# A change to a kernel

A Trainium2 kernel in Tile. Each change is traced through the code before it is run; then its result is given, and at the end why.

## The kernel

This version passes the check below. Lines that stand in the diff are not repeated here, as marked.

~~~python
from contextlib import ExitStack
import concourse.bass as bass
import concourse.tile as tile
from concourse import mybir
from concourse.bass import ts
from concourse.masks import make_identity
from concourse._compat import with_exitstack
F32 = mybir.dt.float32
AF = mybir.ActivationFunctionType
ALU = mybir.AluOpType
AX = mybir.AxisListType
PSUM = bass.MemoryType.PSUM
P = 128
LOWEST = -3.4028234663852886e38
@with_exitstack
def kernel_body(
    ctx: ExitStack,
    tc: tile.TileContext,
    x: bass.AP,
    local_qkv_w: bass.AP,
    sparse_qkv_w: bass.AP,
    memory_bank: bass.AP,
    memory_proj_w: bass.AP,
    mem_out_w: bass.AP,
    mem_out_b: bass.AP,
    pred_in_w: bass.AP,
    pred_in_b: bass.AP,
    pred1_w: bass.AP,
    pred1_b: bass.AP,
    pred2_w: bass.AP,
    pred2_b: bass.AP,
    warboss_w: bass.AP,
    warboss_b: bass.AP,
    ffn_w1: bass.AP,
    ffn_b1: bass.AP,
    ffn_w2: bass.AP,
    ffn_b2: bass.AP,
    out: bass.AP,
):
    nc = tc.nc
    B, S, D = x.shape
    HD = local_qkv_w.shape[1] // 3
    M = memory_bank.shape[0]
    W = ffn_w1.shape[1]
    assert HD == P and D % P == 0 and S % 512 == 0
    NT = S // P
    NP = NT // 2
    NG = NT // 4
    T = 2 * P
    ND = D // P
    NW = W // P
    WC = 2
    NWC = NW // WC
    KTOP = max(1, int(S * 0.1))
    ROUNDS = (KTOP + 7) // 8
    SCALE = HD ** (-0.5)
    EPS = 1e-05
    LOCAL, SPARSE = 0, 1
# ... lines 59 to 67 stand in the diff
            self.engine = engine
        def __getattr__(self, name):
            made = getattr(self.engine, name)
            def issue(*args, **kwargs):
                r = made(*args, **kwargs)
                before = last.get(self.engine)
                if before is not None:
                    tc.add_manual_dep(
                        r.ins,
                        before,
                        mybir.DependencyInfo(
                            mybir.DependencyClass.NoSync, mybir.DependencyReason.DATA
                        ),
                        reason="in_order",
                    )
                last[self.engine] = r.ins.name
                return r
            return issue
# ... lines 86 to 93 stand in the diff
        clock["pe"] += columns
        while rounds and clock["dve"] < clock["pe"]:
            cost = next(rounds[0], None)
            if cost is None:
                rounds.pop(0)
            else:
                clock["dve"] = max(clock["dve"], clock["pe"] - 1600) + cost
    def on(engine, columns):
        clock[engine] = max(clock[engine], clock["pe"]) + columns
    def after(engine, more=SLACK):
        return clock[engine] + more
    def is_ready(c):
        return c[0]() if callable(c[0]) else c[0] <= clock["pe"]
    def run(until):
        while not until():
            for c in chains:
                if is_ready(c):
                    due = next(c[1], None)
                    if due is None:
                        chains.remove(c)
                    else:
                        c[0] = due
                    break
            else:
                columns = next(filler, None) if may_fill() else None
                if columns is not None:
# ... lines 120 to 126 stand in the diff
        chains.append([due, generator])
    def matmul(out, lhsT, rhs, start, stop, columns):
        pe.matmul(out, lhsT, rhs, start=start, stop=stop)
        tick(columns)
    def transpose(out, in_, ident):
        pe.transpose(out, in_, ident)
        tick(P // 2)
    def accumulate(ps, lhs, rhs, columns):
        n = len(lhs)
        for c in range(n):
            matmul(ps, lhs[c], rhs[c], c == 0, c == n - 1, columns)
# ... lines 138 to 160 stand in the diff
        pool.dma_start(out=t, in_=v)
        return t
    NB = NW + 5
    brow = sb.tile([NB, P], F32, tag="tmp", name="brow", bufs=3)
    at = 0
    for v in (ffn_b1, mem_out_b, pred_in_b, pred1_b, pred2_b):
        n = v.shape[0] // P
        pool.dma_start(out=brow[at : at + n, :], in_=v.rearrange("(c p) -> c p", p=P))
        at += n
# ... lines 170 to 189 stand in the diff
    bankT = const.tile([P, M], F32, tag="bankT", name="bankT")
    bank_mo = const.tile([M, HD], F32, tag="bank_mo", name="bank_mo")
    B_MO, B_PI, B_P1, B_P2 = NW, NW + 1, NW + 2, NW + 4
    def bcol(c):
        return biasT[:, c : c + 1]
    def turn_constants():
        pt = ring("pt_b", (P, 4, P))
        transpose(pt[:, 0, :NB], brow, ident[:NB, :NB])
        transpose(pt[:, 1, :M], bank, ident[:M, :M])
        act.copy(biasT, pt[:, 0, :NB])
        copy(bankT, pt[:, 1, :M], 300)
        yield after("act")
        pt = ring("pt_bm", (P, P))
        matmul(pt[:M, :], bankT, w_mo[:, 1, :], True, True, HD)
        copy(bank_mo, pt[:M, :], 200)
        done.add("constants")
    done = set()
    stats = {}
    xnT = {}
    qT = {}
    kT = {}
    vv = {}
    def needs(*keys):
        return lambda: all(k in done for k in keys)
    def ln_stats(b, j, t):
        if j == 0:
            mv = small.tile([P, NT, 2], F32, tag="mv", name=f"mv_{b}")
            rs = small.tile([P, NT], F32, tag="rs", name=f"rs_{b}")
            stats[b] = (mv, rs)
        st = small.tile([P, 6], F32, tag="st", name=f"st_{b}_{j}")
        dve.bn_stats(out=st, in_=t)
        dve.bn_aggr(out=stats[b][0][:, j, :], in_=st)
        on("dve", 540)
    def ln_rstd(b, j0, j1):
        mv, rs = stats[b]
        n = j1 - j0
        ve = small.tile([P, NT], F32, tag="ve", name=f"ve_{b}_{j0}")
        sd = small.tile([P, NT], F32, tag="sd", name=f"sd_{b}_{j0}")
        y = rs[:, j0:j1]
        dve.tensor_scalar_add(ve[:, :n], mv[:, j0:j1, 1], EPS)
        act.activation(sd[:, :n], ve[:, :n], AF.Sqrt)
        dve.reciprocal(y, sd[:, :n])
        dve.tensor_mul(sd[:, :n], y, y)
        dve.tensor_mul(sd[:, :n], sd[:, :n], ve[:, :n])
        dve.tensor_scalar(sd[:, :n], sd[:, :n], -0.5, 1.5, ALU.mult, ALU.add)
        dve.tensor_mul(y, y, sd[:, :n])
        on("dve", 1800)
    def ln_apply(b, j, t):
        mv, rs = stats[b]
        dve.tensor_scalar(t, t, mv[:, j, 0:1], rs[:, j : j + 1], ALU.subtract, ALU.mult)
        on("dve", 330)
        return after("dve")
    def turn_tokens(b, j, t):
        g = j // 4
        if j % 4 == 0:
            xnT[b, g] = sb.tile([P, ND, 512], F32, tag="xnT", name=f"xnT_{b}_{g}", bufs=3)
        pt = ring(f"ptx_{b}_{j}", (P, ND, P))
        for c in range(ND):
# ... lines 248 to 266 stand in the diff
        for j in range(2):
# ... lines 268 to 274 stand in the diff
    def pair_xnT(b, p):
        return [xnT[b, p // 2][:, c, ts(p % 2, T)] for c in range(ND)]
    def project_q(b, p):
        qT[b, p] = sb.tile([P, 2, T], F32, tag="qT", name=f"qT_{b}_{p}", bufs=2)
# ... lines 279 to 352 stand in the diff
    heads = {}
    def scores(b, i, h, s):
        for c in range(S // 512):
            ps = ring(f"sc_{b}_{i}_{h}_{c}", (P, 512))
            matmul(
                ps, qT[b, i // 2][:, h, ts(i % 2, P)], kT[b][:, h, ts(c, 512)], True, True, 512
            )
            copy(s[:, ts(c, 512)], ps, 360)
    def normalize(e, total, name):
        r = small.tile([P, 1], F32, tag="r", name=f"r_{name}", bufs=4)
        dve.reciprocal(r, total)
        on("dve", 100)
        yield after("dve", 100)
        act.activation(e, e, AF.Copy, scale=r)
        on("act", 690)
# ... lines 368 to 373 stand in the diff
            for k in range(4):
                transpose(pt[:, k, :], e[:, ts(4 * c + k, P)], ident)
            copy(probsT[b, i // 2, h][:, ts(c, 4), ts(i % 2, P)], pt, 360)
            yield clock["pe"] + 300
        done.add(("pT", b, i, h))
    def attend(b, p, h):
        ps = ring(f"pa_{b}_{p}_{h}", (P, T))
        accumulate(
            ps,
            [vv[b][:, k, h, :] for k in range(NT)],
            [probsT[b, p, h][:, k, :] for k in range(NT)],
            T,
        )
        o = sb.tile([P, T], F32, tag=f"head{h}", name=f"head_{b}_{p}_{h}")
        copy(o, ps, 220)
# ... lines 389 to 396 stand in the diff
        yield after("act")
        nm = small.tile([P, 1], F32, tag="nm", name=f"nml_{b}_{i}", bufs=4)
        dve.tensor_reduce(nm, e, AX.X, ALU.max, negate=True)
        on("dve", 740)
        yield after("dve", 100)
        total = small.tile([P, 1], F32, tag="total", name=f"totl_{b}_{i}", bufs=4)
        act.activation(e, e, AF.Exp, bias=nm, accum_out=total)
        on("act", 780)
        yield after("act", 100)
# ... lines 406 to 412 stand in the diff
    def sparse_scores(b, i):
        s = sb.tile([P, S], F32, tag="s", name=f"s_{b}_{i}", bufs=2)
        scores(b, i, SPARSE, s)
        return s
    def sparse_select(b, i, s, o):
        ROUND = 1552
        top = small.tile([P, 8], F32, tag="top", name=f"top_{b}_{i}_0", bufs=4)
        dve.max(out=top, in_=s)
        nm = small.tile([P, 1], F32, tag="nm", name=f"nms_{b}_{i}", bufs=4)
        dve.tensor_scalar_mul(nm, top[:, 0:1], -1.0)
        yield ROUND // 2
        o["nm"] = nm
        left = sb.tile([P, S], F32, tag="left", name=f"left_{b}_{i}")
        for r in range(1, ROUNDS):
            dve.match_replace(
                out=left, in_to_replace=top, in_values=s if r == 1 else left, imm_value=LOWEST
            )
            top = small.tile([P, 8], F32, tag="top", name=f"top_{b}_{i}_{r}", bufs=4)
            dve.max(out=top, in_=left)
            yield ROUND
        while "e" not in o:
            yield 100
        e = o["e"]
        last_one = KTOP - 1 - 8 * (ROUNDS - 1)
        total = small.tile([P, 1], F32, tag="total", name=f"tots_{b}_{i}", bufs=4)
        dve.scalar_tensor_tensor(
            out=e,
            in0=s,
            scalar=top[:, last_one : last_one + 1],
            in1=e,
            op0=ALU.is_ge,
            op1=ALU.mult,
            accum_out=total,
        )
# ... lines 447 to 460 stand in the diff
        act.activation(e, s, AF.Exp, bias=o["nm"])
# ... lines 462 to 480 stand in the diff
        ps = ring(f"pms_{n}", (P, 2, M))
        for j in range(2):
            matmul(ps[:, j, :], xp[:, ts(j, P)], bankT, True, True, M)
        e = small.tile([P, 2, M], F32, tag="em", name=f"em_{n}", bufs=1)
        copy(e, ps, 150)
        yield after("act")
        nm = small.tile([P, 2], F32, tag="nmm", name=f"nmm_{n}")
        dve.tensor_reduce(nm, e, AX.X, ALU.max, negate=True)
        on("dve", 150)
        yield after("dve", 100)
        total = small.tile([P, 2], F32, tag="totm", name=f"totm_{n}")
        for j in range(2):
            act.activation(
                e[:, j, :], e[:, j, :], AF.Exp, bias=nm[:, j : j + 1],
                accum_out=total[:, j : j + 1],
            )
            on("act", 230)
        yield after("act", 200)
        r = small.tile([P, 2], F32, tag="rm", name=f"rm_{n}")
        dve.reciprocal(r, total)
        for j in range(2):
            dve.tensor_scalar_mul(e[:, j, :], e[:, j, :], r[:, j : j + 1])
        on("dve", 300)
        yield after("dve")
        pt = ring(f"ptm_{n}", (P, 2, P))
        for j in range(2):
            transpose(pt[:M, j, :], e[:, j, :], ident)
        eT = tmp(f"emT_{n}")
        copy(eT[:M, :], pt[:M].rearrange("p j t -> p (j t)"), 220)
        yield after("act")
        ps = ring(f"pmo_{n}", (P, T))
        accumulate(ps, [w_mo[:, 0, :], bank_mo[:M, :]], [xp, eT[:M, :]], T)
        o = sb.tile([P, T], F32, tag="head2", name=f"head_{n}_2")
        act.activation(o, ps, AF.Identity, bias=bcol(B_MO))
# ... lines 515 to 524 stand in the diff
        yield after("act")
        ps = ring(f"pp1_{n}", (P, 2, T))
        for c in range(2):
            matmul(ps[:, c, :], w_p1[:, 0, ts(c, P)], hi, True, True, T)
        hs = [tmp(f"h1_{n}_{c}") for c in range(2)]
        for c in range(2):
            act.activation(hs[c], ps[:, c, :], AF.Gelu, bias=bcol(B_P1 + c))
            on("act", 600)
        yield after("act")
        ps = ring(f"pp2_{n}", (P, T))
        accumulate(ps, [w_p2[:, c, :] for c in range(2)], hs, T)
        o = sb.tile([P, T], F32, tag="head3", name=f"head_{n}_3")
        act.activation(o, ps, AF.Identity, bias=bcol(B_P2))
        on("act", 260)
# ... lines 539 to 597 stand in the diff
            for j in four:
                ln_stats(0, j, first_x[j])
            ln_rstd(0, 4 * g, 4 * g + 4)
            due = [ln_apply(0, j, first_x[j]) for j in four]
            for j in four:
# ... lines 603 to 619 stand in the diff
        now = begin + n * STEP
        run(lambda: clock["pe"] >= now)
        start(local(b, i))
        if i == 0:
            start(project_values(b), now + 1000)
            if b + 1 < B:
                start(prepare_stats(b + 1), now + 2000)
        if i == 4 and b + 1 < B:
            start(prepare_tokens(b + 1))
        if i % 2:
            if i + 1 < NT:
                def next_q(b=b, p=p):
                    project_q(b, p + 1)
# ... lines 633 to 641 stand in the diff
        if n + 1 < B * NT:
            start(sparse(*divmod(n + 1, NT)), now + int(0.6 * STEP))
    run(needs(("out", B - 1, NP - 1)))
_INS = [
    'L0_attn_x', 'L0_attn_local_qkv_w', 'L0_attn_sparse_qkv_w', 'L0_attn_memory_bank',
    'L0_attn_memory_proj_w', 'L0_attn_mem_out_w', 'L0_attn_mem_out_b', 'L0_attn_pred_in_w',
    'L0_attn_pred_in_b', 'L0_attn_pred1_w', 'L0_attn_pred1_b', 'L0_attn_pred2_w',
    'L0_attn_pred2_b', 'L0_attn_warboss_w', 'L0_attn_warboss_b', 'L0_ffn_w1', 'L0_ffn_b1',
    'L0_ffn_w2', 'L0_ffn_b2',
]
_OUTS = [((8, 1024, 512), 'float32')]
def kernel(**inputs):
    import numpy as _np
    import concourse.bacc as _bacc
    import concourse.tile as _tile
    from concourse import mybir as _mybir
    from concourse.bass_utils import run_bass_kernel_spmd as _run
    nc = _bacc.Bacc("TRN2", target_bir_lowering=False, num_devices=1)
    arrays, args = {}, []
    for name in _INS:
        a = _np.ascontiguousarray(inputs[name])
        arrays[f"in_{name}_dram"] = a
        args.append(nc.dram_tensor(f"in_{name}_dram", a.shape, _mybir.dt.from_np(a.dtype), kind="ExternalInput").ap())
    for i, (shape, dtype) in enumerate(_OUTS):
        dt = _mybir.dt.from_np(_np.dtype(dtype))
        args.append(nc.dram_tensor(f"out_{i}_dram", shape, dt, kind="ExternalOutput").ap())
    with _tile.TileContext(nc) as tc:
        kernel_body(tc, *args)
    r = _run(nc, [arrays], core_ids=[0])
    got = tuple(r.results[0][f"out_{i}_dram"] for i in range(len(_OUTS)))
    return got[0]
~~~

## The check

Each version is built for the chip and then run in the instruction-level simulator with its race detector on. The run must end, and the outputs must be finite and agree with the reference within bounds. A version can fail by a data race, a semaphore race, a deadlock, NaN or inf, wrong values, a read of memory that it has not written, or a refusal by the build. The simulator fills memory that was never written with NaN and refuses most reads of bytes that still belong to an earlier tile. Tile gives a tile its slot at its first write; tiles of one tag take their slots in the order in which the code first writes them, while other ready work may be reordered; a deadlock over slots is found when the kernel is built.

## Change 1, to the kernel above

~~~diff
--- before.py
+++ after.py
@@ -59,9 +59,9 @@
     const = ctx.enter_context(tc.tile_pool(name="const", bufs=1))
     sb = ctx.enter_context(tc.tile_pool(name="sb", bufs=1))
     small = ctx.enter_context(tc.tile_pool(name="small", bufs=2))
+    dram = ctx.enter_context(tc.tile_pool(name="dram", bufs=1, space=bass.MemoryType.DRAM))
     ps_r = ctx.enter_context(tc.tile_pool(name="ps_r", bufs=4, space=PSUM))
-    ps_up = ctx.enter_context(tc.tile_pool(name="ps_up", bufs=2, space=PSUM))
-    ps_f = ctx.enter_context(tc.tile_pool(name="ps_f", bufs=1, space=PSUM))
+    ps_f = ctx.enter_context(tc.tile_pool(name="ps_f", bufs=4, space=PSUM))
     last = {}
     class InOrder:
         def __init__(self, engine):
@@ -86,8 +86,9 @@
     pe, act, dve, pool, sp = (
         InOrder(e) for e in (nc.tensor, nc.scalar, nc.vector, nc.gpsimd, nc.sync)
     )
-    clock = {"pe": 0, "act": 0, "dve": 0}
+    clock = {"pe": 0, "act": 0, "dve": 0, "pool": 0}
     SLACK = 400
+    stuck = [0]
     rounds = []
     chains = []
     def tick(columns):
@@ -120,7 +121,10 @@
                     tick(columns)
                 else:
                     times = [c[0] for c in chains if not callable(c[0])]
-                    if not times and not rounds and not any(map(is_ready, chains)):
+                    if times or rounds or any(map(is_ready, chains)):
+                        stuck[0] = 0
+                    stuck[0] += 1
+                    if stuck[0] > 100:
                         raise RuntimeError("nothing is due")
                     tick(max(1, min(times + [clock["pe"] + 200]) - clock["pe"]))
     def start(generator, due=0):
@@ -138,23 +142,52 @@
     def copy(out, ps, columns):
         act.copy(out, ps)
         on("act", columns)
+    def on_pool(op, out, in0, in1):
+        getattr(pool, op)(out, in0, in1)
+        n = 1
+        for d in out.shape[1:]:
+            n *= d
+        on("pool", 60 + int(1.42 * n))
     def ring(name, shape):
         return ps_r.tile(list(shape), F32, tag="r", name=name)
     ident = const.tile([P, P], F32, tag="ident", name="ident")
     make_identity(nc, ident)
-    def load_x(name, b, j):
-        t = sb.tile([P, D], F32, tag="x", name=f"{name}_{b}_{j}", bufs=4)
+    def load_x(name, b, j, tag="x"):
+        t = sb.tile([P, D], F32, tag=tag, name=f"{name}_{b}_{j}", bufs=1 if tag == "x" else 2)
         sp.dma_start(out=t, in_=x[b, ts(j, P), :])
         return t
-    first_x = [load_x("xl", 0, j) for j in range(4)]
-    w_qkv = const.tile([P, ND, 2, 3 * HD], F32, tag="w_qkv", name="w_qkv")
-    for h, w in ((SPARSE, sparse_qkv_w), (LOCAL, local_qkv_w)):
-        sp.dma_start(out=w_qkv[:, :, h, :], in_=w.rearrange("(c p) n -> p c n", p=P))
+    lent = [0]
+    def can_borrow(n):
+        return lambda: lent[0] + n <= 2
+    def borrow(name, *parts):
+        lent[0] += 1
+        t = sb.tile([P, ND, 2 * HD], F32, tag="ws", name=name, bufs=2)
+        at = 0
+        for w in parts:
+            v = w.rearrange("(c p) n -> p c n", p=P)
+            if v.shape[1] == ND:
+                sp.dma_start(out=t[:, :, at : at + v.shape[2]], in_=v)
+                at += v.shape[2]
+            else:
+                t = t.rearrange("p c n -> p (c n)").rearrange("p (c n) -> p c n", n=v.shape[2])
+                sp.dma_start(out=t, in_=v)
+        return t
+    def give_back(n=1):
+        lent[0] -= n
+    qkv = (local_qkv_w, sparse_qkv_w)
+    AHEAD = 8000
+    def borrow_qkv(name, which):
+        return borrow(name, *[w[:, which * HD : (which + 1) * HD] for w in qkv])
+    first_x = [load_x("xl", 0, j, ("o", "xr")[j // 2]) for j in range(4)]
+    first_k = borrow_qkv("wk_0", 1)
+    for h in range(2):
         t = sb.tile([P, 2, D], F32, tag="s", name=f"xl_0_{h}", bufs=2)
         for k in range(2):
-            j = len(first_x)
-            sp.dma_start(out=t[:, k], in_=x[0, ts(j, P), :])
+            sp.dma_start(out=t[:, k], in_=x[0, ts(4 + 2 * h + k, P), :])
             first_x.append(t[:, k])
+    w_q = const.tile([P, ND, 2, HD], F32, tag="w_q", name="w_q")
+    for h in range(2):
+        sp.dma_start(out=w_q[:, :, h, :], in_=qkv[h][:, :HD].rearrange("(c p) n -> p c n", p=P))
     def load_const(name, ap):
         v = ap.rearrange("(c p) n -> p c n", p=P)
         t = const.tile([P, v.shape[1], v.shape[2]], F32, tag=name, name=name)
@@ -170,20 +203,10 @@
     bank = const.tile([M, HD], F32, tag="bank", name="bank")
     pool.dma_start(out=bank, in_=memory_bank)
     w_mo = load_const("w_mo", mem_out_w)
-    w1 = const.tile([P, ND, W], F32, tag="w1", name="w1")
-    w1v = ffn_w1.rearrange("(c p) n -> p c n", p=P)
-    w2 = const.tile([P, NW, D], F32, tag="w2", name="w2")
-    w2v = ffn_w2.rearrange("(c p) n -> p c n", p=P)
-    for c in range(4):
-        pool.dma_start(out=w1[:, :, ts(c, W // 4)], in_=w1v[:, :, ts(c, W // 4)])
-        pool.dma_start(out=w2[:, ts(c, NW // 4), :], in_=w2v[:, ts(c, NW // 4), :])
     b2 = const.tile([P, D], F32, tag="b2", name="b2")
     pool.dma_start(out=b2, in_=ffn_b2.partition_broadcast(P))
-    w_mp = load_const("w_mp", memory_proj_w)
-    w_pi = load_const("w_pi", pred_in_w)
     w_p1 = load_const("w_p1", pred1_w)
     w_p2 = load_const("w_p2", pred2_w)
-    w_wb = load_const("w_wb", warboss_w)
     wb = const.tile([P, D], F32, tag="wb", name="wb")
     pool.dma_start(out=wb, in_=warboss_b.partition_broadcast(P))
     biasT = const.tile([P, NB], F32, tag="biasT", name="biasT")
@@ -248,19 +271,19 @@
             transpose(pt[:, c, :], t[:, ts(c, P)], ident)
         copy(xnT[b, g][:, :, ts(j % 4, P)], pt, 360)
         done.add(("xnT", b, j))
-    def project_k(b, g, h):
+    def project_k(b, g, h, w):
         if b not in kT:
             kT[b] = sb.tile([P, 2, S], F32, tag="kT", name=f"kT_{b}")
         ps = ring(f"pk_{b}_{g}_{h}", (P, 512))
         accumulate(
             ps,
-            [w_qkv[:, c, h, HD : 2 * HD] for c in range(ND)],
+            [w[:, c, ts(h, HD)] for c in range(ND)],
             [xnT[b, g][:, c, :] for c in range(ND)],
             512,
         )
         copy(kT[b][:, h, ts(g, 512)], ps, 360)
         done.add(("k", b, g, h))
-    def project_v(b, q):
+    def project_v(b, q, w):
         if q == 0:
             vv[b] = sb.tile([P, NT, 2, HD], F32, tag="v", name=f"v_{b}")
         ps = ring(f"pv_{b}_{q}", (P, 2, 2, HD))
@@ -268,7 +291,7 @@
             accumulate(
                 ps[:, j],
                 [xnT[b, q // 2][:, c, ts(2 * (q % 2) + j, P)] for c in range(ND)],
-                [w_qkv[:, c, :, 2 * HD :] for c in range(ND)],
+                [w[:, c, :] for c in range(ND)],
                 2 * HD,
             )
         copy(vv[b][:, ts(q, 2)], ps, 360)
@@ -279,74 +302,193 @@
         ps = ring(f"pq_{b}_{p}", (P, 2, T))
         for h in range(2):
             accumulate(
-                ps[:, h, :], [w_qkv[:, c, h, :HD] for c in range(ND)], pair_xnT(b, p), T
+                ps[:, h, :], [w_q[:, c, h, :] for c in range(ND)], pair_xnT(b, p), T
             )
         act.activation(qT[b, p], ps, AF.Copy, scale=SCALE)
         on("act", 360)
         done.add(("q", b, p))
+    H = D // 2
+    GROUPS = B * NG
+    def plan():
+        LAG = 3
+        for g in range(GROUPS):
+            for k in range(NWC):
+                yield "up", g, k
+                if k >= LAG:
+                    yield "down", 2 * g, k - LAG
+            for k in range(NWC - LAG, NWC):
+                yield "down", 2 * g, k
+            for k in range(NWC):
+                yield "down", 2 * g + 1, k
+    order_of_chunks = list(plan())
+    w_dram = {
+        (kind, k): dram.tile([P, 7, H], F32, tag=f"{kind}_{k}", name=f"w_{kind}_{k}_dram")
+        for kind in ("up", "down")
+        for k in range(NWC)
+    }
+    w_tiles = {}
+    w1v = ffn_w1.rearrange("(h c p) (u k n) -> p h c u k n", h=2, p=P, u=2, n=P)
+    w2v = ffn_w2.rearrange("(h k p) n -> p h k n", h=2, p=P)
+    def halves(ap):
+        return ap.rearrange("p (c n) -> p c n", c=2)
+    def load_chunk(at):
+        if at >= len(order_of_chunks):
+            return
+        kind, n, k = order_of_chunks[at]
+        w = sb.tile([P, 7, H], F32, tag="w", name=f"w_{kind}_{n}_{k}", bufs=4)
+        w_tiles[kind, n, k] = w
+        if n:
+            sp.dma_start(out=w, in_=w_dram[kind, k])
+            return
+        extra = sb.tile([P, H], F32, tag="tmp", name=f"x_{kind}_{k}", bufs=3)
+        if kind == "up":
+            for slot, u, h in ((0, 0, 0), (1, 0, 1), (4, 1, 1)):
+                sp.dma_start(out=halves(w[:, slot]), in_=w1v[:, h, :, u, k])
+            sp.dma_start(out=halves(extra), in_=w1v[:, 0, :, 1, k])
+            on_pool("tensor_add", w[:, 5], extra, w[:, 4])
+            on_pool("tensor_sub", w[:, 2], w[:, 5], w[:, 0])
+            on_pool("tensor_sub", w[:, 3], w[:, 0], extra)
+            on_pool("tensor_sub", w[:, 6], w[:, 1], w[:, 2])
+        else:
+            for slot, h, d in ((0, 0, 0), (1, 1, 0), (6, 1, 1)):
+                sp.dma_start(out=w[:, slot], in_=w2v[:, h, k, ts(d, H)])
+            sp.dma_start(out=extra, in_=w2v[:, 0, k, H:])
+            on_pool("tensor_sub", w[:, 5], extra, w[:, 0])
+            on_pool("tensor_sub", w[:, 2], w[:, 6], w[:, 5])
+            on_pool("tensor_sub", w[:, 3], w[:, 6], extra)
+            on_pool("tensor_sub", w[:, 4], w[:, 1], w[:, 2])
+        sp.dma_start(out=w_dram[kind, k], in_=w)
+    def twice(ap):
+        return ap.unsqueeze(1).to_broadcast([P, 2, H])
+    def add_products(m):
+        on_pool("tensor_add", m[:, 1:3], m[:, 1:3], twice(m[:, 0]))
+        on_pool("tensor_add", m[:, 3:7:3], m[:, 3:7:3], twice(m[:, 2]))
+        on_pool("tensor_add", m[:, 6], m[:, 6], m[:, 5])
+        on_pool("tensor_add", m[:, 4:6], m[:, 4:6], twice(m[:, 3]))
     gate = {}
-    at_pair = [0, 0]
+    tokens = {}
+    hidden = {}
+    operands = {}
+    wants = [lambda: True]
     def may_fill():
-        b, p = at_pair
-        return b == B or needs("constants", ("xnT", b, 2 * p), ("xnT", b, 2 * p + 1))()
+        return wants[0]()
+    def token_sums(g):
+        b, q = divmod(g, NG)
+        if g:
+            yield needs(("up", g - 1), *[("xnT", b, 4 * q + j) for j in range(4)])
+            yield after("act", 0)
+        t = sb.tile([P, 4, 2, T], F32, tag="t", name=f"t_{g}")
+        xs = xnT[b, q]
+        b11, b12, b21, b22 = (xs[:, ts(h, 2), ts(j, T)] for h in range(2) for j in range(2))
+        on_pool("tensor_sub", t[:, 0], b12, b11)
+        on_pool("tensor_sub", t[:, 1], b22, t[:, 0])
+        on_pool("tensor_sub", t[:, 2], b22, b12)
+        on_pool("tensor_sub", t[:, 3], b21, t[:, 1])
+        yield after("pool")
+        tokens[g] = (b11, b21, t[:, 1], t[:, 2], t[:, 3], t[:, 0], b22)
+    def hidden_units(g, k, m):
+        add_products(m)
+        yield after("pool")
+        for j, slots in enumerate(((1, 4), (6, 5))):
+            h = sb.tile([P, 2, T], F32, tag=f"h{j}", name=f"h_{2 * g + j}_{k}", bufs=(4, NWC)[j])
+            for u in range(2):
+                act.activation(h[:, u], m[:, slots[u]], AF.Relu, bias=bcol(k + NWC * u))
+                on("act", 280)
+            hidden[2 * g + j, k] = h
+        units_made[0] += 1
+    units_made = [0]
+    sums_made = [0]
+    downs_made = [0]
+    def hidden_sums():
+        for _, n, k in [c for c in order_of_chunks if c[0] == "down"]:
+            yield lambda: (n, k) in hidden and sums_made[0] < downs_made[0] + 3
+            yield after("act", 0)
+            h = hidden.pop((n, k))
+            a11, a21, a12, a22 = (h[:, u, ts(j, P)] for u in range(2) for j in range(2))
+            s = sb.tile([P, 4, P], F32, tag="hs", name=f"hs_{n}_{k}", bufs=3)
+            on_pool("tensor_add", s[:, 0], a21, a22)
+            on_pool("tensor_sub", s[:, 1], s[:, 0], a11)
+            on_pool("tensor_sub", s[:, 2], a11, a21)
+            on_pool("tensor_sub", s[:, 3], a12, s[:, 1])
+            operands[n, k] = (a11, a12, s[:, 1], s[:, 2], a22, s[:, 0], s[:, 3])
+            sums_made[0] += 1
+            due = after("pool")
+            wanted_at[n, k] = due
+    wanted_at = {}
+    def make_gate(n, m):
+        add_products(m)
+        gs = [m[:, 1:7:5], m[:, 4:6]]
+        for g in gs:
+            on_pool("tensor_add", g, g, b2.rearrange("p (h n) -> p h n", h=2))
+        yield after("pool")
+        for g in gs:
+            act.activation(g, g, AF.Silu)
+            on("act", 360)
+        b, p = divmod(n, NP)
+        gate[b, p] = gs
+        done.add(("gate", b, p))
     def feed_forward():
-        hidden = {}
-        acc = {}
-        def up(b, p, c):
-            at_pair[:] = b, p
-            ps = ps_up.tile([P, WC, T], F32, tag="up", name=f"ph_{b}_{p}_{c}")
-            h = sb.tile([P, WC, T], F32, tag="h", name=f"h_{b}_{p}_{c}", bufs=4)
-            rhs = pair_xnT(b, p)
-            for k in range(WC):
-                w = WC * c + k
-                for d in range(ND):
+        sums = []
+        for at, (kind, n, k) in enumerate(order_of_chunks):
+            if kind == "up":
+                wants[0] = lambda: (
+                    "constants" in done and n in tokens and units_made[0] > n * NWC + k - 2
+                )
+            else:
+                wants[0] = lambda: (n, k) in operands and wanted_at[n, k] <= clock["pe"] and (
+                    k < NWC - 1 or n == 0 or ("out", *divmod(n - 1, NP)) in done
+                )
+            yield 0
+            if kind == "down":
+                wants[0] = lambda: True
+            load_chunk(at + 3)
+            w = w_tiles.pop((kind, n, k))
+            if kind == "up":
+                m = sb.tile([P, 7, T], F32, tag="u", name=f"u_{n}_{k}", bufs=2)
+            elif k == NWC - 1:
+                m = sb.tile([P, 7, H], F32, tag="m", name=f"m_{n}")
+            for i in range(7):
+                if kind == "up":
+                    if i % 2 == 0:
+                        ps = ring(f"ph_{n}_{k}_{i}", (P, 2, T))
+                    for c in range(2):
+                        pe.matmul(
+                            ps[:, i % 2], halves(w[:, i])[:, c], tokens[n][i][:, c],
+                            start=c == 0, stop=c == 1,
+                        )
+                        yield T
+                else:
+                    if i % 2 == 0:
+                        if k == 0:
+                            sums.append(
+                                ps_f.tile([P, 2, H], F32, tag="f", name=f"f_{n}_{i}")
+                            )
+                        ps = sums[i // 2]
                     pe.matmul(
-                        ps[:, k, :], w1[:, d, ts(w, P)], rhs[d], start=d == 0, stop=d == ND - 1
+                        ps[:, i % 2], operands[n, k][i], w[:, i],
+                        start=(k == 0 and i % 2 == 0), stop=(k == NWC - 1),
+                        skip_group_check=True,
                     )
-                    yield T
-            for k in range(WC):
-                act.activation(h[:, k, :], ps[:, k, :], AF.Relu, bias=bcol(WC * c + k))
-                on("act", 280)
-            hidden[b, p, c] = h
-        def down(b, p, c):
-            if c == 0:
-                acc[b, p] = ps_f.tile([P, 2, D], F32, tag="f", name=f"f_{b}_{p}")
-            h = hidden.pop((b, p, c))
-            for k in range(WC):
-                w = WC * c + k
-                for j in range(2):
-                    pe.matmul(
-                        acc[b, p][:, j, :], h[:, k, ts(j, P)], w2[:, w, :],
-                        start=(w == 0), stop=(w == NW - 1),
-                    )
-                    yield D
-            if c == NWC - 1:
-                g = sb.tile([P, 2, D], F32, tag="g", name=f"g_{b}_{p}")
-                for j in range(2):
-                    dve.tensor_add(g[:, j], acc[b, p][:, j], b2)
-                    on("dve", 420)
-                act.activation(g, g, AF.Silu)
-                on("act", 700)
-                gate[b, p] = g
-                done.add(("gate", b, p))
-        before = None
-        for b in range(B):
-            for p in range(NP):
-                yield 0
-                at_pair[:] = b, p
-                yield 0
-                yield from up(b, p, 0)
-                if before:
-                    yield from down(*before, NWC - 1)
-                yield from up(b, p, 1)
-                for c in range(2, NWC):
-                    yield from up(b, p, c)
-                    yield from down(b, p, c - 2)
-                yield from down(b, p, NWC - 2)
-                before = (b, p)
-        at_pair[:] = B, 0
-        yield from down(*before, NWC - 1)
+                    yield H
+                if (i % 2 or i == 6) and (kind == "up" or k == NWC - 1):
+                    a = i - i % 2
+                    copy(m[:, a : i + 1], ps[:, : i + 1 - a], 180 * (i + 1 - a))
+            if kind == "up":
+                start(hidden_units(n, k, m))
+                if k == NWC - 1:
+                    tokens.pop(n)
+                    done.add(("up", n))
+                    if n + 1 < GROUPS:
+                        start(token_sums(n + 1))
+            else:
+                operands.pop((n, k))
+                downs_made[0] += 1
+                if k == NWC - 1:
+                    sums = []
+                    start(make_gate(n, m))
     filler = feed_forward()
+    for at in range(3):
+        load_chunk(at)
     next(filler)
     probs = {}
     probsT = {}
@@ -368,6 +510,8 @@
         yield after("act")
     def transpose_probs(b, i, h, e):
         if i % 2 == 0:
+            if (b, i) != (0, 0):
+                yield needs(("head", *divmod(b * NP + i // 2 - 1, NP), h))
             probsT[b, i // 2, h] = sb.tile([P, NT, T], F32, tag=f"pT{h}", name=f"pT_{b}_{i}_{h}")
         for c in range(NT // 4):
             pt = ring(f"ptp_{b}_{i}_{h}_{c}", (P, 4, P))
@@ -389,8 +533,11 @@
         heads[b, p, h] = o
         done.add(("head", b, p, h))
     def before_pair(b, p):
-        return [] if (b, p) == (0, 0) else [("out", *divmod(b * NP + p - 1, NP))]
+        return [] if (b, p) == (0, 0) else [("joined", *divmod(b * NP + p - 1, NP))]
     def local(b, i):
+        yield needs(("q", b, i // 2), *[("k", b, g, LOCAL) for g in range(NG)])
+        if (b, i) != (0, 0):
+            yield needs(("pT", *divmod(b * NT + i - 1, NT), LOCAL))
         e = sb.tile([P, S], F32, tag="el", name=f"el_{b}_{i}")
         scores(b, i, LOCAL, e)
         done.add(("local scores", b, i))
@@ -406,7 +553,7 @@
         yield from normalize(e, total, f"l_{b}_{i}")
         yield from transpose_probs(b, i, LOCAL, e)
         if i % 2:
-            yield needs(*before_pair(b, i // 2))
+            yield needs(("v", b), *before_pair(b, i // 2))
             yield clock["pe"] + SLACK
             attend(b, i // 2, LOCAL)
         done.add(("local", b, i))
@@ -447,14 +594,16 @@
         yield ROUND // 2
         o["total"] = total
     def sparse(b, i):
+        n = b * NT + i
         yield needs(("q", b, i // 2), *[("k", b, g, SPARSE) for g in range(NG)])
+        if n > 1:
+            yield needs(("chosen", n - 2))
         yield clock["pe"] + SLACK
         s = sparse_scores(b, i)
         yield after("act")
         o = {}
         rounds.append(sparse_select(b, i, s, o))
         yield lambda: "nm" in o
-        n = b * NT + i
         if n:
             yield needs(("pT", *divmod(n - 1, NT), SPARSE))
         e = sb.tile([P, S], F32, tag="es", name=f"es_{b}_{i}")
@@ -462,19 +611,20 @@
         on("act", 670)
         o["e"] = e
         yield lambda: "total" in o
+        done.add(("chosen", n))
         yield after("dve", 100)
         yield from normalize(e, o["total"], f"s_{b}_{i}")
         yield from transpose_probs(b, i, SPARSE, e)
         if i % 2:
             yield clock["pe"] + SLACK
+            yield needs(("v", b), *before_pair(b, i // 2))
             attend(b, i // 2, SPARSE)
-            start(finish_pair(b, i // 2))
     def tmp(name):
         return sb.tile([P, T], F32, tag="tmp", name=name, bufs=3)
-    def memory_head(b, p):
+    def memory_head(b, p, w):
         n = f"{b}_{p}"
         ps = ring(f"pmp_{n}", (P, T))
-        accumulate(ps, [w_mp[:, c, :] for c in range(ND)], pair_xnT(b, p), T)
+        accumulate(ps, [w[:, c, :HD] for c in range(ND)], pair_xnT(b, p), T)
         xp = tmp(f"xp_{n}")
         copy(xp, ps, 220)
         yield after("act")
@@ -515,10 +665,10 @@
         on("act", 260)
         heads[b, p, 2] = o
         done.add(("head", b, p, 2))
-    def prediction_head(b, p):
+    def prediction_head(b, p, w):
         n = f"{b}_{p}"
         ps = ring(f"ppi_{n}", (P, T))
-        accumulate(ps, [w_pi[:, c, :] for c in range(ND)], pair_xnT(b, p), T)
+        accumulate(ps, [w[:, c, HD:] for c in range(ND)], pair_xnT(b, p), T)
         hi = tmp(f"hi_{n}")
         act.activation(hi, ps, AF.Identity, bias=bcol(B_PI))
         on("act", 260)
@@ -539,59 +689,84 @@
         heads[b, p, 3] = o
         done.add(("head", b, p, 3))
     def finish_pair(b, p):
-        yield needs(("gate", b, p), *[("head", b, p, h) for h in range(4)])
+        yield needs(*[("head", b, p, h) for h in (LOCAL, 2, 3)])
+        if (b, p) != (0, 0):
+            yield needs(("out", *divmod(b * NP + p - 1, NP)))
+        yield can_borrow(2)
+        done.add(("borrowed", b, p))
+        both = [borrow(f"wb_{b}_{p}_{k}", warboss_w[ts(k, T), :]) for k in range(2)]
+        xs = [load_x("xr", b, 2 * p + j, "xr") for j in range(2)]
+        yield clock["pe"] + AHEAD
+        yield needs(("head", b, p, SPARSE))
         yield after("act")
         order = (LOCAL, 2, 3, SPARSE)
-        g = gate.pop((b, p))
+        os = []
         for j in range(2):
-            xi = load_x("xr", b, 2 * p + j)
             ps = ring(f"po_{b}_{p}_{j}", (P, D))
             accumulate(
                 ps,
                 [heads[b, p, h][:, ts(j, P)] for h in order],
-                [w_wb[:, h, :] for h in order],
+                [both[h // 2][:, h % 2, :] for h in order],
                 D,
             )
-            yield clock["pe"] + 200
-            dve.tensor_add(ps, ps, wb)
-            dve.tensor_mul(g[:, j], g[:, j], ps)
-            on("dve", 830)
-            pool.tensor_add(xi, xi, g[:, j])
-            pool.dma_start(out=out[b, ts(2 * p + j, P), :], in_=xi)
+            o = sb.tile([P, D], F32, tag="o", name=f"o_{b}_{p}_{j}", bufs=2)
+            copy(o, ps, 360)
+            on_pool("tensor_add", o, o, wb)
+            os.append(o)
+        give_back(2)
+        done.add(("joined", b, p))
+        yield needs(("gate", b, p))
+        yield after("act")
+        for j, o in enumerate(os):
+            on_pool("tensor_mul", halves(o), halves(o), gate[b, p][j])
+            on_pool("tensor_add", xs[j], xs[j], o)
+            pool.dma_start(out=out[b, ts(2 * p + j, P), :], in_=xs[j])
         done.add(("out", b, p))
     def prepare_stats(b):
+        yield needs(("xnT", b - 1, NT - 1))
         for j in range(NT):
             t = load_x("xs", b, j)
-            yield clock["pe"] + 4 * 1500
+            yield clock["pe"] + AHEAD // 2
             ln_stats(b, j, t)
-            yield clock["pe"] + STEP // 3
+            yield clock["pe"] + STEP // 6
         ln_rstd(b, 0, NT)
         done.add(("rstd", b))
     def prepare_tokens(b):
         yield needs(("rstd", b))
         for j in range(NT):
             if j == 4:
-                yield lambda: at_pair[0] == b or at_pair[1] >= 2
-                yield needs(("out", b - 1, 1))
+                yield needs(
+                    ("up", (b - 1) * NG), ("head", b - 1, 1, 2), ("head", b - 1, 1, 3),
+                    *[("up", (b - 1) * NG - 1)] * (b > 1),
+                )
                 yield clock["pe"] + 8000
             t = load_x("xl", b, j)
-            yield clock["pe"] + 1500
+            yield clock["pe"] + AHEAD // 2
             yield ln_apply(b, j, t)
             turn_tokens(b, j, t)
-            yield clock["pe"] + STEP // 8
+            yield clock["pe"] + 1000
     def project_keys(b):
+        yield can_borrow(1)
+        w = borrow_qkv(f"wk_{b}", 1)
+        yield clock["pe"] + AHEAD
         yield needs(("local scores", b - 1, NT - 1), ("xnT", b, NT - 1))
         for h in (SPARSE, LOCAL):
             for g in range(NG):
-                project_k(b, g, h)
+                project_k(b, g, h, w)
                 yield clock["pe"] + 700
+        give_back()
         project_q(b, 0)
     def project_values(b):
+        yield can_borrow(1)
+        w = borrow_qkv(f"wv_{b}", 2)
+        yield clock["pe"] + AHEAD
         if b:
             yield needs(("head", b - 1, NP - 1, SPARSE), ("head", b - 1, NP - 1, LOCAL))
         for q in range(NT // 2):
-            project_v(b, q)
+            project_v(b, q, w)
             yield clock["pe"] + 700
+        give_back()
+        done.add(("v", b))
     def first_tokens():
         for g in range(NG):
             four = range(4 * g, 4 * g + 4)
@@ -603,17 +778,20 @@
                 yield due[j % 4]
                 turn_tokens(0, j, first_x[j])
             yield after("act", 200)
-            project_k(0, g, SPARSE)
+            project_k(0, g, SPARSE, first_k)
             if g == 0:
                 project_q(0, 0)
                 start(turn_constants())
-    STEP = int(0.985 * (12400 + NW * (ND * T + 2 * D) // 2))
+                start(token_sums(0))
+                start(hidden_sums())
+    STEP = int(0.985 * (12415 + NWC * (2 * 7 * T + 2 * 7 * H) // 4))
     start(first_tokens())
     start(sparse(0, 0))
     run(needs(("k", 0, NG - 1, SPARSE)))
     for g in range(NG):
-        project_k(0, g, LOCAL)
-    begin = clock["pe"] + 1000
+        project_k(0, g, LOCAL, first_k)
+    give_back()
+    begin = clock["pe"] + 20000
     for n in range(B * NT):
         b, i = divmod(n, NT)
         p = i // 2
@@ -633,9 +811,16 @@
                     yield 0
                 start(next_q(), now + STEP // 4)
             def two_heads(b=b, p=p):
+                if (b, p) != (0, 0):
+                    yield needs(("borrowed", *divmod(b * NP + p - 1, NP)))
+                yield can_borrow(1)
+                w = borrow(f"wmp_{b}_{p}", memory_proj_w, pred_in_w)
+                yield clock["pe"] + AHEAD
                 yield needs(*before_pair(b, p))
-                yield from prediction_head(b, p)
-                yield from memory_head(b, p)
+                yield from prediction_head(b, p, w)
+                yield from memory_head(b, p, w)
+                give_back()
+                start(finish_pair(b, p))
             start(two_heads(), now + 1500)
         if i == NT - 1 and b + 1 < B:
             start(project_keys(b + 1), now + 1500)
~~~

### Trace

1. Hunks in order.
- Pools: a DRAM pool is added, `ps_up` is dropped, `ps_f` goes to 4 buffers.
- Clock and stuck: a Pool clock, and 100 tries before "nothing is due".
- `on_pool`; `load_x` with tags "x" (1), "o" and "xr" (2 each); `borrow`/`give_back` over tag "ws" (2).
- Resident `w1`, `w2`, `w_mp`, `w_pi` and `w_wb` go; only `w_q` stays of the qkv weights.
- `project_k`/`project_v`/heads take borrowed weights.
- The FFN becomes a seven-product scheme with tags w(4), u(2), t, h0(4), h1(NWC), hs(3), m, and DRAM copies of the combined weights.
- Guards: pT, el, s, v, joined, out, borrowed, up.

2. PSUM. `ring` tiles are at most 512 fp32, so one bank each, 4 buffers. `ps_f.tile([P, 2, H])` with H=256 is 2 KiB, 4 buffers. 4+4 = 8 banks, exactly full.

3. Accumulation bits. `start=(k == 0 and i % 2 == 0)`: at k=0, i=0 clears the bank's bits and writes columns 0-255. i=1 has no start, finds its columns 256-511 clear and overwrites. For k=1..7 both add. i=6 opens its own bank. The Trainium skill's PSUM page states this very idiom: first_mm only on the first matmul in the bank, groups on disjoint columns. In "up", i=1 c=0 starts again and clears the bits of the finished i=0 half, whose data stays. Sound.

4. Up algebra. A11=(u0,h0) is slot 0, A12 slot 1, A22 slot 4, `extra`=A21. Slot 5=A21+A22=S1, slot 2=S1−A11=S2, slot 3=A11−A21=S3, slot 6=A12−S2=S4. Tokens: t0=B12−B11=T1, t1=B22−T1=T2, t2=B22−B12=T3, t3=B21−T2. The tuple `(b11, b21, t1, t2, t3, t0, b22)` gives m0=A11B11, m1=A12B21, m2=S2T2, m3=S3T3, m4=A22(B21−T2), m5=S1T1, m6=S4B22. `add_products`: m1=C11; m2=U2; m3=U3; m6=m6+U2+m5=C12; m4=C21; m5=C22. `((1, 4), (6, 5))` then gives both unit halves for each token half, and `bcol(k + NWC * u)` matches the `(u k n)` order. Correct.

5. Down algebra. a11,a21,a12,a22 unpack with u outer and j inner, which is right. hs holds S1,S2,S3,S4. w slots: 0=B11, 1=B21, 6=B22, 5=B12−B11, 2=B22−T1, 3=B22−B12, 4=B21−T2. Operand order (a11,a12,S2,S3,a22,S1,S4) pairs slot by slot. The products are linear, so summing over k before recombining holds. `m[:, 1:7:5]` is (C11,C12), `m[:, 4:6]` is (C21,C22): the two token blocks that `halves(o)` multiplies. fp32 throughout, and the top-k scores do not pass through this scheme.

6. Borrowed layouts. [P,4,256] takes two [P,4,128] parts; a warboss half of 256 rows is [P,2,512], the same 1024 elements, read by `both[h // 2][:, h % 2, :]`. The parts order is local, sparse, matching `ts(h, HD)` and `vv[..., h, :]`.

7. Pool legality. Every `on_pool` operand is SBUF (m, t, hs, w, `extra`, h0/h1, xnT, o, xs, gate, b2, wb); PSUM is left by `copy` or `activation` on ScalarE. The old DVE reads of PSUM in `finish_pair` are gone, replaced by `copy(o, ps, 360)`.

8. Does a slot's new first write come before its old readers are issued? The engines run in code order, so that could lock.
- w: chunk at+3 loads at chunk at, over at−1, whose matmuls are issued.
- u: `units_made[0] > n * NWC + k - 2` means chunk k−2 is finished.
- h0: units k reuse k−4; the plan puts down k−4 before up k.
- h1: 8 buffers, and the next group's ups follow all downs of 2g+1.
- hs: `sums_made < downs_made + 3` covers 3 buffers.
- m: the last down waits for `("out", n-1)`.
- t: waits `("up", g-1)`.
- f: copies at k=NWC−1 precede the next k=0.

9. Attention tags. s waits `("chosen", n - 2)`, el waits pT, pT waits head of the previous pair, heads wait "joined", xr and o wait the previous "out". x has one slot: `prepare_stats(b)` waits `("xnT", b-1, NT-1)`, so the two users do not overlap.

10. tmp has 3 slots shared by `extra`. `extra`'s readers are issued inside `load_chunk`; a head holds at most two (h1 pair, or xp and emT), leaving one. brow's readers are issued later, yet its transposes need no later SP load.

11. xnT, 3 slots: (2,0) goes over (0,1), with no explicit guard at j=0. Its last readers are up(1) and heads of (0,3). `prepare_tokens(2)` starts at step 12, after rstd(2); up(1) falls near step 7 and the heads near 8. The order rests on the planned clock, with several steps of margin.

12. Can borrowing lock the chains? `project_values(b)` holds one slot while waiting for heads of (b−1,3), which need joined(b−1,2), which needs two slots. If `finish_pair(b-1,2)` had not yet borrowed at step 8, nothing would move. By the clock: STEP is about 26,300 (taking W=2048); two_heads(2) starts at step 5 and ends near 6; out(1) needs gate(1), at 57,344 filler columns, about 4 steps. finish_pair(2) therefore borrows near step 6, before keys (7) and values (8). finish_pair(3) borrows after values give back. Held by timing, not by a line.

13. Space, taking W=2048 and M=128, in bytes per partition.
- Work tags: x 2048, o 4096, xr 4096, ws 8192, s 8192, tmp 3072, xnT 24576, kT 8192, v 8192, qT 4096, w 28672, t 8192, u 14336, h0 8192, h1 16384, hs 6144, m 7168, pT 16384, heads 4096, left/el/es 12288: 196,608.
- Constants: ident 512, w_q 4096, w_mo 1024, bank 512, b2 2048, w_p1 and w_p2 2048, wb 2048, biasT 96, bankT and bank_mo 1024: 13,408.
- Small: about 1,088 plus em 1,024.
- Sum: 212,128 against about 208 KiB. It fits by under 1 KiB; W and M are not printed.

14. DRAM copies: `w_dram` are pool tiles, so the store at n=0 and later loads are ordered by Tile. Chunks with n>0 load only after the n=0 store is issued.

15. Weighing. No wrong value, race or unwritten read was found. The riskiest new access is the one-bank accumulation of two halves, closed by `start=(k == 0 and i % 2 == 0)`. What remains is the tight space (H) and the slot or borrowing order held by the clock (D). The forecast is a pass, with a deadlock as the likeliest alternative.

Verdict before the run: it passes the check (chance of passing: 71 in 100).

### Result

The version passed the check.

## Why change 1 passed

A near version deadlocked:

~~~text
DeadlockException: Deadlock detected!
Tile xl_3_6_8035 (needed by I-8036, InstDMACopy from kernel.py::72) is waiting for a slot of tag 'x' of pool 'sb' (bufs=1); all of that tag's slots are held by xs_4_0_8024.
If the tiles on a line above must be live at the same time, raise bufs= for their tag or give some of them another tag.
  line 852, in kernel: with _tile.TileContext(nc) as tc:
~~~

From that version to this one:

~~~diff
--- before.py
+++ after.py
@@ -724,9 +724,10 @@
         done.add(("out", b, p))
     def prepare_stats(b):
+        yield needs(("xnT", b - 1, NT - 1))
         for j in range(NT):
             t = load_x("xs", b, j)
-            yield clock["pe"] + 4 * 1500
+            yield clock["pe"] + AHEAD // 2
             ln_stats(b, j, t)
-            yield clock["pe"] + STEP // 3
+            yield clock["pe"] + STEP // 6
         ln_rstd(b, 0, NT)
         done.add(("rstd", b))
@@ -744,5 +745,5 @@
             yield ln_apply(b, j, t)
             turn_tokens(b, j, t)
-            yield clock["pe"] + STEP // 8
+            yield clock["pe"] + 1000
     def project_keys(b):
         yield can_borrow(1)
~~~

The place most exposed is tag `x`. The change cuts it from four slots to `bufs=1 if tag == "x"`, and two chains share it: `prepare_stats` (`xs`) and `prepare_tokens` (`xl`).

The near version's message says `xl_3_6` waits for the slot held by `xs_4_0`. Without `yield needs(("xnT", b - 1, NT - 1))`, stats for batch 4 could load `xs_4_0` while tokens of batch 3 still had tiles to load. The likely cycle is this. `xs_4_0` frees its slot only after its `bn_stats`, which code order placed 6000 clock units later (`4 * 1500`). Tokens wait only `AHEAD // 2`, 4000, so `ln_apply` of `xl_3_6` could be issued on VectorE first. `InOrder` then holds `bn_stats` behind an instruction whose load needs that very slot. The message names the tiles, not this pair of VectorE instructions.

In this version `("xnT", b, j)` is added only after the transposes of tile j are issued, so stats start after the last token tile. The reverse order comes from `yield needs(("rstd", b))`. The diff also changes three waits (`4 * 1500`, `STEP // 3` and `STEP // 8`). Those only move the planned clock, while the guard alone rules out the overlap that the message names; the two runs do not test the guard apart from the waits. The deciding rule is from the message: all slots of the tag are held. The build found that deadlock, so nothing was simulated.

On a chip. No chip run of this version is shown, and a pass in the simulator leaves that open.

The trace in hindsight. Step 9 decided it: it cites `("xnT", b-1, NT-1)` and concludes "the two users do not overlap", the guard whose absence matches the near version's message. It leaves out the reverse guard, `needs(("rstd", b))`. Step 13's terms recount to 196,608 + 13,408 + 2,112 = 212,128, but rest on W=2048 and M=128, which are not printed. The pass shows that the kernel fits and that the clock-held orders of steps 11 and 12 did not lock in this build. It does not show that another plan would hold; that is not run.

To carry over. When a tag shared by two interleaved chains is cut to one slot and each engine is held in code order, check that a printed guard in each direction keeps one chain's loads from starting before the other's last reader is issued.
